# A change to a kernel

A Trainium2 kernel in raw Bass. Each change is traced through the code before it is run; then its result is given, and at the end why.

## The inputs

From the reference program:

~~~python
kernel_name = 'mk_adaln_d1_jaxref_r8_9651f8'
~~~

The reference program's inputs, by name, type and shape:

~~~text
L0_attn_x: float32 [16, 256, 128]
L0_attn_Wq: float32 [128, 128]
L0_attn_bq: float32 [128]
L0_attn_Wk: float32 [128, 128]
L0_attn_bk: float32 [128]
L0_attn_Wv: float32 [128, 128]
L0_attn_bv: float32 [128]
L0_attn_Wo: float32 [128, 128]
L0_attn_bo: float32 [128]
L0_attn_W1: float32 [128, 512]
L0_attn_b1: float32 [512]
L0_attn_W2: float32 [512, 128]
L0_attn_b2: float32 [128]
L0_attn_g1: float32 [128]
L0_attn_beta1: float32 [128]
L0_attn_g2: float32 [128]
L0_attn_beta2: float32 [128]
L0_ffn_W_r: float32 [128, 128]
L0_ffn_W_k: float32 [128, 128]
L0_ffn_W_v: float32 [128, 128]
L0_ffn_mu_r: float32 [128]
L0_ffn_mu_k: float32 [128]
L0_c: float32 [16, 128]
L0_wmod: float32 [128, 768]
~~~

## The kernel

This version passes the check below. Parts that the changes do not touch are left out, as marked.

~~~python
from contextlib import ExitStack
import numpy as np
import concourse.bass as bass
from concourse import mybir
F32 = mybir.dt.float32
BF16 = mybir.dt.bfloat16
ALU = mybir.AluOpType
ACT = mybir.ActivationFunctionType
S, L, D = 16, 256, 128
NC = L // 128
H, DH = 16, 8
FF = 4
# ... lines 13 to 19 stand in the diff
    with ExitStack() as ctx:
        def sb(name, shape, dt=F32):
            return ctx.enter_context(nc.sbuf_tensor(name, shape, dt))
        def sem(name):
            return ctx.enter_context(nc.semaphore(name))
        banks = [ctx.enter_context(nc.psum_tensor(f"bank{i}", [128, 512], F32)) for i in range(8)]
        wq, wk, wv, wo = (sb(n, [128, D]) for n in ("wq", "wk", "wv", "wo"))
        w1 = sb("w1", [128, FF * 128])
        w2 = sb("w2", [128, FF, D])
        wmod = sb("wmod", [128, 6 * D])
        mix_w = sb("mix_w", [128, 3, D])
        mix_wT = sb("mix_wT", [128, 3 * D])
# ... lines 32 to 46 stand in the diff
        gate_sign = sb("gate_sign", [S, 2, D])
        gate_pos = sb("gate_pos", [S, 2, D])
        gate_size = sb("gate_size", [S, 2, D])
        gates = sb("gates", [S, 2, D])
        mod_rows = sb("mod_rows", [S, 4, D])
# ... lines 52 to 60 left out
        x_all = sb("x_all", [128, S * NC, D])
        bv_row = [sb(f"bv_row{p}", [128, D]) for p in range(2)]
        gm_rows = [sb(f"gm_rows{p}", [128, 3, D]) for p in range(2)]
        n1 = [sb(f"n1_{p}", [128, NC, D]) for p in range(2)]
        hT = [sb(f"hT{p}", [128, L]) for p in range(2)]
        exp_k = sb("exp_k", [128, NC, D])
        k_sb = sb("k_sb", [128, NC, D])
        exp_q = sb("exp_q", [128, L])
        qT = sb("qT", [128, L])
        a_sb = sb("a_sb", [128, D + 1])
        wv_mod = sb("wv_mod", [128, D])
        ksum = a_sb[:, D:D + 1]
        kv_raw = sb("kv_raw", [128, D])
        kvs = sb("kvs", [128, D + H])
        den = sb("den", [128, NC, H])
        rden = sb("rden", [128, NC, H])
        att = sb("att", [128, NC, D])
        attT = sb("attT", [128, L])
        ny = sb("ny", [128, NC, D])
        x1T = sb("x1T", [128, L])
        hid = sb("hid", [128, FF, L])
        z1 = sb("z1", [128, NC, D])
# ... lines 83 to 92 stand in the diff
        wv_gate = sb("wv_gate", [128, D])
# ... lines 94 to 103 stand in the diff
        row_loaded, bias_loaded, rows_stored = map(sem, ("row_loaded", "bias_loaded", "rows_stored"))
        bv_in = [sem(f"bv_in{p}") for p in range(2)]
        gm_in = [sem(f"gm_in{p}") for p in range(2)]
# ... lines 107 to 125 stand in the diff
        out_dram = out.rearrange("s (c p) d -> s p c d", p=128)
        def chunked(bank):
            return bank[:, 0:NC * D].rearrange("p (c d) -> p c d", c=NC)
        def steps(eng, step):
            for t in range(STEPS_DEEP + 1):
                step(0, t)
            with eng.Fori(STEPS_DEEP // 2, S // 2 - 1) as j:
                for off in (1, 2):
# ... lines 134 to 139 stand in the diff
            if isinstance(count, int):
                count = min(count, most)
                if count <= 0:
                    return
            eng.wait_ge(signal, count)
        block = ctx.enter_context(nc.Block())
        @block.sync
        def _(sp):
            sp.dma_start(x_all[:, 0:NC, :], x_dram[:, 0:NC, :]).then_inc(x_in[0], 16)
# ... lines 149 to 151 left out
            sp.dma_start(x_all[:, NC:2 * NC, :], x_dram[:, NC:2 * NC, :]).then_inc(x_in[1], 16)
            sp.dma_start(wv[:, :], a["Wv"]).then_inc(wvo_loaded, 16)
            sp.dma_start(wo[:, :], a["Wo"]).then_inc(wvo_loaded, 16)
            sp.dma_start(x_all[:, 2 * NC:4 * NC, :], x_dram[:, 2 * NC:4 * NC, :]).then_inc(x_in[2], 16)
# ... lines 156 to 159 left out
            sp.dma_start(x_all[:, 4 * NC:, :], x_dram[:, 4 * NC:, :]).then_inc(x_in[3], 16)
            sp.wait_ge(dve_setup, 8)
            sp.dma_start(scratch, mod_rows[:, :, :]).then_inc(rows_stored, 16)
            sp.wait_ge(rows_stored, 16)
            def load_bv(j, off):
# ... lines 165 to 167 left out
                need(sp, kvr_ok, s - 1)
                sp.dma_start(bv_row[p][:, :], scratch[bass.ds(s, 1), BV_ROW, :].broadcast_to([128, D])).then_inc(bv_in[p], 16)
            def load_gm(j, off):
# ... lines 171 to 173 left out
                need(sp, wvg_ok, s - 1)
                sp.dma_start(gm_rows[p][:, :, :],
                             scratch[bass.ds(s, 1), G_ROW:, :].broadcast_to([128, 3, D])).then_inc(gm_in[p], 16)
            def store(j, off):
# ... lines 178 to 180 left out
                need(sp, out_ok, s + 1)
                sp.dma_start(out_dram[bass.ds(s, 1), :, :, :].squeeze(0), out_sb[:, :, :]).then_inc(stored, 16)
# ... lines 183 to 188 left out
            sp.wait_ge(stored, 16 * S)
        @block.scalar
        def _(act):
# ... lines 192 to 195 left out
            for i, name in enumerate(("bk", "bq", "bo", "b2")):
                act.dma_start(bias3[:, i, :], a[name].rearrange("(a d) -> a d", a=1).broadcast_to([3, D])).then_inc(bias_loaded, 16)
            for i, name in enumerate(("g2", "beta2", "bv")):
                act.dma_start(row_in[:, i, :], a[name].rearrange("(a d) -> a d", a=1).broadcast_to([S, D])).then_inc(row_loaded, 16)
            act.wait_ge(pe_setup, 1)
            nc.scalar.activation(tanh_c[:, :], banks[0][:, 0:S], ACT.Tanh, scale=0.5).then_inc(act_setup, 1)
            act.wait_ge(pe_setup, 2)
            nc.scalar.activation(vec_cols[:, :], banks[5][:, 0:8], ACT.Copy).then_inc(act_setup, 1)
            act.wait_ge(pe_setup, 6)
            nc.scalar.activation(mix_wT[:, :], banks[7][:, 0:3 * D], ACT.Copy).then_inc(act_setup, 1)
            act.wait_ge(act_setup, 2)
            def col(i):
# ... lines 208 to 234 stand in the diff
                        if f == 2:
                            need(act, w1b_mm, sd + 1)
                        last = nc.scalar.activation(hid[:, f, :], banks[7 if f < 2 else 6][:, (f % 2) * L:(f % 2 + 1) * L],
# ... lines 238 to 256 stand in the diff
            nc.gpsimd.memset(ident[:, :], 0.0).then_inc(const_pool, 1)
            nc.gpsimd.memset(headmask[:, :, :], 1.0).then_inc(const_pool, 1)
            pool.wait_ge(const_pool, 2)
            nc.gpsimd.affine_select(out=ident[:, :], in_=ident[:, :], compare_op=ALU.not_equal, fill=1.0, base=0,
                                    pattern=[[-1, 128]], channel_multiplier=1).then_inc(const_pool, 1)
            nc.gpsimd.affine_select(out=headmask[:, :, :], in_=headmask[:, :, :], compare_op=ALU.is_ge, fill=0.0,
                                    base=0, pattern=[[-DH, H], [0, DH]], channel_multiplier=1).then_inc(const_pool, 1)
            pool.wait_ge(const_pool, 4)
# ... lines 265 to 277 stand in the diff
                if live(j, off - 4):
                    need(pool, stored, 16 * se, 16 * S)
                    need(pool, prod_ok, se + 1)
                    nc.gpsimd.tensor_tensor(out_sb[:, :, :], x2[off % 2][:, :, :], prod[:, :, :],
# ... lines 282 to 298 stand in the diff
                    nc.gpsimd.tensor_tensor(xb[:, :, :], x_all[:, bass.ds(NC * sd, NC), :],
# ... lines 300 to 315 stand in the diff
        def _(dve):
# ... lines 317 to 348 stand in the diff
            dve.wait_ge(const_pool, 5)
            nc.vector.tensor_scalar(bias3[:, 0:2, :], bias3[:, 0:2, :], 1.0, None, ALU.add).then_inc(parts, 1)
            dve.wait_ge(parts, 1)
            nc.vector.tensor_copy(part_hi[:, :, :], bias3[:, :, :]).then_inc(parts, 1)
            dve.wait_ge(parts, 2)
            nc.vector.tensor_tensor(rest1[:, :, :], bias3[:, :, :], part_hi[:, :, :], ALU.subtract).then_inc(parts, 1)
            dve.wait_ge(parts, 3)
            nc.vector.tensor_copy(part_mid[:, :, :], rest1[:, :, :]).then_inc(parts, 1)
            dve.wait_ge(parts, 4)
            nc.vector.tensor_tensor(rest2[:, :, :], rest1[:, :, :], part_mid[:, :, :], ALU.subtract).then_inc(parts, 1)
            dve.wait_ge(parts, 5)
            nc.vector.tensor_copy(part_lo[:, :, :], rest2[:, :, :]).then_inc(parts, 1)
            nc.vector.tensor_scalar(pick1[:, :, :], part_hi[:, :, :], ident[0:3, 0:1], None, ALU.mult).then_inc(parts, 1)
            dve.wait_ge(parts, 7)
            nc.vector.scalar_tensor_tensor(pick2[:, :, :], part_mid[:, :, :], ident[0:3, 1:2], pick1[:, :, :], ALU.mult,
                                           ALU.add).then_inc(parts, 1)
            dve.wait_ge(parts, 8)
# ... lines 366 to 373 stand in the diff
                raw = banks[2][0:S, 0:2 * D].rearrange("p (k d) -> p k d", k=2)
                nc.vector.tensor_scalar(gate_sign[:, :, :], raw, 0.0, 2.0, ALU.is_ge, ALU.mult)
                nc.vector.tensor_scalar(gate_pos[:, :, :], raw, 0.25, None, ALU.max).then_inc(dve_setup, 1)
                dve.wait_ge(dve_setup, 4)
                nc.vector.scalar_tensor_tensor(gate_size[:, :, :], raw, -1.0, gate_pos[:, :, :], ALU.mult,
                                               ALU.max).then_inc(dve_setup, 1)
                dve.wait_ge(dve_setup, 5)
                nc.vector.scalar_tensor_tensor(gates[:, :, :], gate_sign[:, :, :], -1.0, gate_size[:, :, :], ALU.add,
                                               ALU.mult).then_inc(dve_setup, 1)
                dve.wait_ge(dve_setup, 6)
                nc.vector.tensor_tensor(mod_rows[:, G_ROW, :], gates[:, 0, :], row_in[:, 0, :], ALU.mult)
                nc.vector.tensor_tensor(mod_rows[:, GB_ROW, :], gates[:, 0, :], row_in[:, 1, :], ALU.mult)
# ... lines 386 to 486 stand in the diff
            pe.wait_ge(const_pool, 5)
            pe.wait_ge(c_loaded, 16)
            nc.tensor.transpose(banks[0][:, 0:S], c_in[:, :], ident[0:S, 0:S]).then_inc(pe_setup, 1)
            pe.wait_ge(vec_loaded, 80)
            nc.tensor.transpose(banks[5][:, 0:8], vec_rows[:, :], ident[0:8, 0:8]).then_inc(pe_setup, 1)
            pe.wait_ge(dve_setup, 2)
            pe.wait_ge(wmod_loaded, 16)
            for i, chunk in enumerate((1, 4, 0, 3)):
                last = nc.tensor.matmul(banks[1][:, i * S:(i + 1) * S], wmod[:, chunk * D:(chunk + 1) * D], siluT[:, :],
                                        start=True, stop=True)
            last.then_inc(pe_setup, 1)
            for i, chunk in enumerate((2, 5)):
                last = nc.tensor.matmul(banks[2][0:S, i * D:(i + 1) * D], siluT[:, :], wmod[:, chunk * D:(chunk + 1) * D],
                                        start=True, stop=True)
# ... lines 501 to 507 stand in the diff
            last.then_inc(pe_setup, 1)
            pe.wait_ge(kq_loaded, 32)
            pe.wait_ge(w1_loaded, 16)
            pe.wait_ge(w2_loaded, 16)
            pe.wait_ge(parts, 9)
            pe.wait_ge(act_setup, 3)
            wrT, wkT = mix_wT[:, 0:D], mix_wT[:, D:2 * D]
            def transpose_in(bank, tile, signal):
                for c in range(NC):
                    last = nc.tensor.transpose(bank[:, c * 128:(c + 1) * 128], tile[:, c, :], ident[:, :])
                last.then_inc(signal, 1)
            def bias_into(bank, i):
                nc.tensor.matmul(chunked(bank), ones3[:, 0:128], bias_parts[:, i:i + 1, :].broadcast_to([3, NC, D]),
                                 start=True, stop=False)
            def residual_into(bank, tileT, c):
                return nc.tensor.matmul(bank[:, c * D:(c + 1) * D], tileT[:, c * 128:(c + 1) * 128], ident[:, :],
                                        start=False, stop=False, is_transpose=RES_TRANSPOSE)
            def feed_forward_out(f0, f1):
                for f in range(f0, f1):
                    for c in range(NC):
                        last = nc.tensor.matmul(banks[6][:, c * D:(c + 1) * D], hid[:, f, c * 128:(c + 1) * 128], w2[:, f, :],
                                                start=False, stop=(f == FF - 1 and c == NC - 1))
                return last
            def step(j, off):
                t = 2 * j + off
                sa, sb_, sd, sc, se = t, t - 1, t - 2, t - 3, t - 4
                if live(j, off):
# ... lines 535 to 552 stand in the diff
                    need(pe, wvg_ok, se + 1)
                    need(pe, kvr_ok, se + 4)
                    for c in range(NC):
                        last = nc.tensor.matmul(banks[3][:, c * D:(c + 1) * D], ksqT[:, c * 128:(c + 1) * 128], wv_gate[:, :],
                                                start=True, stop=True)
                    last.then_inc(v_mm, 1)
                if live(j, off):
                    need(pe, hT_ok, sa + 1)
                    need(pe, k_ok, sa)
                    bias_into(banks[4], 0)
                    for c in range(NC):
                        last = nc.tensor.matmul(banks[4][:, c * D:(c + 1) * D], hT[off % 2][:, c * 128:(c + 1) * 128],
                                                wk[:, :], start=False, stop=(c == NC - 1))
                    last.then_inc(k_mm, 1)
                    need(pe, q_ok, sa)
                    need(pe, tanh_ok, sa - 3)
# ... lines 569 to 577 stand in the diff
                    need(pe, reluk_ok, sd - 1)
                    for f in range(2):
                        last = nc.tensor.matmul(banks[7][:, f * L:(f + 1) * L], w1[:, f * 128:(f + 1) * 128], x1T[:, :],
                                                start=True, stop=True)
                    last.then_inc(w1a_mm, 1)
                    need(pe, z1_ok, sd)
                    for f in range(2):
# ... lines 585 to 602 stand in the diff
                        need(pe, prod_ok, se + 1)
                    else:
                        need(pe, kvr_ok, sa)
                    for c in range(NC):
                        nc.tensor.matmul(banks[3][:, 0:D], n1[off % 2][:, c, :], k_sb[:, c, :], start=(c == 0),
                                         stop=(c == NC - 1))
                    for c in range(NC):
# ... lines 610 to 615 stand in the diff
                    for c in range(NC):
                        residual_into(banks[6], x1T, c)
                    feed_forward_out(0, 2)
                if live(j, off):
                    need(pe, a_ok, sa + 1)
                    need(pe, wvm_ok, sa + 1)
                    nc.tensor.matmul(banks[3][:, 0:D], a_sb[:, 0:D], wv_mod[:, :], start=True, stop=True).then_inc(kv_mm, 1)
                if live(j, off - 2):
# ... lines 624 to 636 stand in the diff
_INS = {f"L0_attn_{n}": n for n in _NAMES}
_INS |= {f"L0_ffn_{n}": n for n in ("W_r", "W_k", "W_v", "mu_r", "mu_k")}
_INS |= {"L0_c": "c", "L0_wmod": "wmod"}
def kernel(**inputs):
# ... lines 641 to 644 left out
    for name, short in _INS.items():
        arr = np.ascontiguousarray(inputs[name])
        arrays[f"in_{name}"] = arr
        aps[short] = nc.dram_tensor(f"in_{name}", arr.shape, mybir.dt.from_np(arr.dtype), kind="ExternalInput").ap()
    out = nc.dram_tensor("out", (S, L, D), F32, kind="ExternalOutput").ap()
    scratch = nc.dram_tensor("mod_rows_dram", (S, 4, D), F32, kind="Internal").ap()
# ... lines 651 to 653 left out
~~~

## The check

Each version is built for the chip and then run in the instruction-level simulator with its race detector on. The run must end, and the outputs must be finite and agree with the reference within bounds. A version can fail by a data race, a semaphore race, a deadlock, NaN or inf, wrong values, a read of memory that it has not written, or a refusal by the build. The simulator fills memory that was never written with NaN and refuses most reads of bytes that still belong to an earlier tile. The race detector takes semaphore waits and drains, with what follows from them, as order. Queue order serves between TensorE's matmuls and transposes, except in the row-tile case below; on another engine it does not order a compute instruction's write after an earlier compute instruction's read, whatever the distance. It also counts as data races, when nothing orders them, two engines on one PSUM bank and 32-partition quadrant, reads included; two matmuls from different row tiles of one tiling mode into one bank and quadrant; and two Pool instructions in which different Q7 cores both read or both write the same 16 partitions, the cores being counted from each operand's start partition. A wait on an engine's compute instruction covers its earlier compute instructions. Most reads of SBUF or PSUM bytes last written under another tensor's name are refused, padding included.

## Change 1, to the kernel above

~~~diff
--- before.py
+++ after.py
@@ -13,7 +13,7 @@
 EPS_ATTN = 1e-6
 EPS_LN = 1e-5
 STEPS_DEEP = 4
-CA, CB, SA, SB = range(4)
+CA, CB, SA, SB, MOVE, KEEP, FIRST, KINDS = 0, 1, 2, 3, 4, 6, 8, 10
 BV_ROW, G_ROW, GB_ROW, GATE_ROW = range(4)
 ROWS = ("bq", "g1", "beta1", "b1", "mu_r", "mu_k")
 def build(nc, a, out, scratch):
@@ -32,15 +32,15 @@
         ident = sb("ident", [128, 128])
         ones = sb("ones", [128, 1])
         headmask = sb("headmask", [128, H, DH])
-        power = sb("power", [128, NC])
-        eps = sb("eps", [128, NC])
+        power = sb("power", [128, 3 * NC])
+        eps = sb("eps", [128, 3 * NC])
         ones3 = sb("ones3", [3, L], BF16)
         neg1 = sb("neg1", [128, 1])
         c_in = sb("c_in", [S, D])
         tanh_c = sb("tanh_c", [128, S])
         silu2 = sb("silu2", [128, S])
         siluT = sb("siluT", [128, S])
-        modT = sb("modT", [128, 4 * S])
+        modT = sb("modT", [128, KINDS, S])
         vec_rows = sb("vec_rows", [8, 128])
         vec_cols = sb("vec_cols", [128, 8])
         row_in = sb("row_in", [S, 3, D])
@@ -83,10 +83,8 @@
         xb = sb("xb", [128, NC, D])
         x2 = [sb(f"x2_{p}", [128, NC, D]) for p in range(2)]
         n3 = sb("n3", [128, NC, D])
-        h2T = sb("h2T", [128, 1 + L])
-        diff = sb("diff", [128, L])
-        xrT = sb("xrT", [128, L])
-        xkT = sb("xkT", [128, L])
+        keepT = sb("keepT", [128, 2, L])
+        mixT = sb("mixT", [128, 2, L])
         tanh_r = sb("tanh_r", [128, NC, D])
         relu_k = sb("relu_k", [128, L])
         ksqT = sb("ksqT", [128, L])
@@ -94,10 +92,11 @@
         prod = sb("prod", [128, NC, D])
         out_sb = sb("out_sb", [128, NC, D])
         NORMS = ("n1", "ny", "z", "n3")
-        stats = {n: sb(f"stats_{n}", [128, NC, 6]) for n in NORMS}
-        mv = {n: sb(f"mv_{n}", [128, NC, 2]) for n in NORMS}
-        vare = {n: sb(f"vare_{n}", [128, NC]) for n in NORMS}
-        rstd = {n: sb(f"rstd_{n}", [128, NC]) for n in NORMS}
+        chunks = {"n1": S * NC, "ny": NC, "z": NC, "n3": NC}
+        stats = {n: sb(f"stats_{n}", [128, chunks[n], 6]) for n in NORMS}
+        mv = {n: sb(f"mv_{n}", [128, chunks[n], 2]) for n in NORMS}
+        vare = {n: sb(f"vare_{n}", [128, chunks[n]]) for n in NORMS}
+        rstd = {n: sb(f"rstd_{n}", [128, chunks[n]]) for n in NORMS}
         x_in = [sem(f"x_in{i}") for i in range(4)]
         c_loaded, wmod_loaded, vec_loaded, kq_loaded = map(sem, ("c_loaded", "wmod_loaded", "vec_loaded", "kq_loaded"))
         wvo_loaded, w1_loaded, w2_loaded, mix_loaded = map(sem, ("wvo_loaded", "w1_loaded", "w2_loaded", "mix_loaded"))
@@ -107,19 +106,19 @@
         stored = sem("stored")
         const_pool, const_dve = sem("const_pool"), sem("const_dve")
         pe_setup, act_setup, dve_setup = sem("pe_setup"), sem("act_setup"), sem("dve_setup")
-        parts = sem("parts")
+        parts, shift_cols = sem("parts"), sem("shift_cols")
         (hT_mm, u_mm, x1T_mm, v_mm, k_mm, q_mm, attT_mm, w1a_mm, w1b_mm, h2T_mm, y_mm, aks_mm, z_mm, r_mm,
          kk_mm, kv_mm) = map(sem, ("hT_mm u_mm x1T_mm v_mm k_mm q_mm attT_mm w1a_mm w1b_mm h2T_mm y_mm aks_mm "
                                    "z_mm r_mm kk_mm kv_mm").split())
-        (hT_ok, x1T_ok, expk_ok, expq_ok, attT_ok, hida_ok, hidb_ok, h2T_ok, a_ok, tanh_ok, reluk_ok) = map(
-            sem, "hT_ok x1T_ok expk_ok expq_ok attT_ok hida_ok hidb_ok h2T_ok a_ok tanh_ok reluk_ok".split())
-        (n1_ok, ny_ok, n3_ok, k_ok, q_ok, wvm_ok, kvr_ok, den_ok, rden_ok, att_ok, z1_ok, x2_ok, mix_ok,
-         prod_ok) = map(sem, ("n1_ok ny_ok n3_ok k_ok q_ok wvm_ok kvr_ok den_ok rden_ok att_ok z1_ok x2_ok mix_ok "
+        (hT_ok, x1T_ok, wvm_ok, expk_ok, expq_ok, attT_ok, hida_ok, hidb_ok, keep_ok, a_ok, tanh_ok, reluk_ok, ksq_ok) = map(
+            sem, ("hT_ok x1T_ok wvm_ok expk_ok expq_ok attT_ok hida_ok hidb_ok keep_ok a_ok tanh_ok reluk_ok "
+                 "ksq_ok").split())
+        (n1_ok, ny_ok, n3_ok, k_ok, q_ok, kvr_ok, den_ok, rden_ok, att_ok, z1_ok, x2_ok, mix_ok,
+         prod_ok) = map(sem, ("n1_ok ny_ok n3_ok k_ok q_ok kvr_ok den_ok rden_ok att_ok z1_ok x2_ok mix_ok "
                               "prod_ok").split())
         stats_ok = {n: sem(f"stats_ok_{n}") for n in NORMS}
         mv_ok = {n: sem(f"mv_ok_{n}") for n in NORMS}
-        s16_ok, kv_ok, xb_ok, diff_ok, ksq_ok, wvg_ok, out_ok = map(
-            sem, "s16_ok kv_ok xb_ok diff_ok ksq_ok wvg_ok out_ok".split())
+        s16_ok, kv_ok, xb_ok, wvg_ok, out_ok = map(sem, "s16_ok kv_ok xb_ok wvg_ok out_ok".split())
         vare_ok = {n: sem(f"vare_ok_{n}") for n in NORMS}
         rstd_ok = {n: sem(f"rstd_ok_{n}") for n in NORMS}
         x_dram = a["x"].rearrange("s (c p) d -> p (s c) d", p=128)
@@ -134,6 +133,7 @@
                     step(j, off)
             for t in range(S - 1, S + STEPS_DEEP):
                 step(0, t)
+        batches = [(0, 1), (1, 4), (4, 7), (7, 10), (10, 13), (13, 16)]
         def live(j, off):
             return not isinstance(j, int) or 0 <= off < S
         def need(eng, signal, count, most=S):
@@ -208,27 +208,29 @@
                 return vec_cols[:, i:i + 1]
             g1_col, beta1_col = col(0), col(1)
             act.wait_ge(dve_setup, 3)
+            act.wait_ge(shift_cols, 2)
+            act.wait_ge(wvo_loaded, 32)
+            def mod_col(kind, s):
+                return modT[:, kind, bass.ds(s, 1)]
             def step(j, off):
                 t = 2 * j + off
                 sa, sb_, sd, sc = t, t - 1, t - 2, t - 3
                 if live(j, off):
                     need(act, y_mm, sa - 1)
+                    need(act, kv_mm, sa)
                     need(act, hT_mm, sa + 1)
-                    nc.scalar.activation(hT[off % 2][:, :], banks[0][:, 0:L], ACT.Identity,
-                                         scale=modT[:, bass.ds(CA * S + t, 1)],
-                                         bias=modT[:, bass.ds(SA * S + t, 1)]).then_inc(hT_ok, 1)
+                    nc.scalar.activation(hT[off % 2][:, :], banks[0][:, 0:L], ACT.Identity, scale=mod_col(CA, sa),
+                                         bias=mod_col(SA, sa)).then_inc(hT_ok, 1)
                 if live(j, off - 2):
                     need(act, x1T_mm, sd + 1)
                     nc.scalar.activation(x1T[:, :], banks[2][:, 0:L], ACT.Identity, scale=g1_col,
                                          bias=beta1_col).then_inc(x1T_ok, 1)
                 if live(j, off):
+                    nc.scalar.activation(wv_mod[:, :], wv[:, :], ACT.Copy, scale=mod_col(CA, sa)).then_inc(wvm_ok, 1)
                     need(act, k_mm, sa + 1)
                     nc.scalar.activation(exp_k[:, :, :], chunked(banks[4]), ACT.Exp, bias=neg1[:, :]).then_inc(expk_ok, 1)
                     need(act, q_mm, sa + 1)
                     nc.scalar.activation(exp_q[:, :], banks[5][:, 0:L], ACT.Exp, bias=neg1[:, :]).then_inc(expq_ok, 1)
-                if live(j, off - 1):
-                    need(act, attT_mm, sb_ + 1)
-                    nc.scalar.activation(attT[:, :], banks[0][:, 0:L], ACT.Copy).then_inc(attT_ok, 1)
                 if live(j, off - 2):
                     need(act, w1a_mm, sd + 1)
                     for f in range(FF):
@@ -238,19 +240,26 @@
                                                     ACT.Relu, bias=col(4 + f))
                         if f % 2:
                             last.then_inc(hidb_ok if f == 3 else hida_ok, 1)
-                if live(j, off - 3):
-                    need(act, h2T_mm, sc + 1)
-                    nc.scalar.activation(h2T[:, 1:1 + L], banks[2][:, 0:L], ACT.Identity,
-                                         scale=modT[:, bass.ds(CB * S + sc, 1)],
-                                         bias=modT[:, bass.ds(SB * S + sc, 1)]).then_inc(h2T_ok, 1)
+                if live(j, off - 1):
+                    need(act, attT_mm, sb_ + 1)
+                    nc.scalar.activation(attT[:, :], banks[0][:, 0:L], ACT.Copy).then_inc(attT_ok, 1)
                 if live(j, off):
                     need(act, aks_mm, sa + 1)
                     nc.scalar.activation(a_sb[:, :], banks[3][:, 0:D + 1], ACT.Copy).then_inc(a_ok, 1)
                 if live(j, off - 3):
+                    need(act, mix_ok, sc)
+                    need(act, h2T_mm, sc + 1)
+                    nc.scalar.activation(keepT[:, :, 0:1], modT[:, FIRST:FIRST + 2, bass.ds(sc, 1)], ACT.Copy)
+                    for i in range(2):
+                        last = nc.scalar.activation(keepT[:, i, 1:L], banks[2][:, 0:L - 1], ACT.Identity,
+                                                    scale=mod_col(KEEP + i, sc), bias=mod_col(SB, sc))
+                    last.then_inc(keep_ok, 1)
+                    need(act, kk_mm, sc + 1)
+                    nc.scalar.activation(relu_k[:, :], banks[7][:, 0:L], ACT.Relu).then_inc(reluk_ok, 1)
+                    need(act, reluk_ok, sc + 1)
+                    nc.scalar.activation(ksqT[:, :], relu_k[:, :], ACT.Square).then_inc(ksq_ok, 1)
                     need(act, r_mm, sc + 1)
                     nc.scalar.activation(tanh_r[:, :, :], chunked(banks[5]), ACT.Tanh, scale=0.5).then_inc(tanh_ok, 1)
-                    need(act, kk_mm, sc + 1)
-                    nc.scalar.activation(relu_k[:, :], banks[7][:, 0:L], ACT.Relu).then_inc(reluk_ok, 1)
             steps(act, step)
         @block.gpsimd
         def _(pool):
@@ -265,13 +274,19 @@
             nc.gpsimd.affine_select(out=headmask[:, :, :], in_=headmask[:, :, :], compare_op=ALU.is_ge, fill=0.0,
                                     base=DH - 1, pattern=[[DH, H], [0, DH]], channel_multiplier=-1).then_inc(const_pool, 1)
             pool.wait_ge(const_pool, 5)
-            pool.wait_ge(const_dve, 6)
-            def norm_scale(name, count):
+            pool.wait_ge(const_dve, 5)
+            def norm_scale(name, count, first=0, last=NC):
+                n = last - first
                 need(pool, mv_ok[name], count)
-                nc.gpsimd.tensor_tensor(vare[name][:, :], mv[name][:, :, 1], eps[:, :], ALU.add).then_inc(vare_ok[name], 1)
+                nc.gpsimd.tensor_tensor(vare[name][:, first:last], mv[name][:, first:last, 1], eps[:, 0:n],
+                                        ALU.add).then_inc(vare_ok[name], 1)
                 need(pool, vare_ok[name], count)
-                nc.gpsimd.tensor_tensor(rstd[name][:, :], vare[name][:, :], power[:, :], ALU.pow).then_inc(rstd_ok[name], 1)
-            norm_scale("n1", 1)
+                nc.gpsimd.tensor_tensor(rstd[name][:, first:last], vare[name][:, first:last], power[:, 0:n],
+                                        ALU.pow).then_inc(rstd_ok[name], 1)
+            def batch_scale(i):
+                norm_scale("n1", i + 1, NC * batches[i][0], NC * batches[i][1])
+            batch_scale(0)
+            batch_scale(1)
             def step(j, off):
                 t = 2 * j + off
                 sa, sb_, sd, sc, se = t, t - 1, t - 2, t - 3, t - 4
@@ -282,17 +297,6 @@
                                             ALU.add).then_inc(out_ok, 1)
                 if live(j, off - 3):
                     norm_scale("n3", sc + 1)
-                if live(j, off + 1):
-                    norm_scale("n1", sa + 2)
-                if live(j, off - 3):
-                    need(pool, h2T_ok, sc + 1)
-                    nc.gpsimd.tensor_tensor(diff[:, :], h2T[:, 1:1 + L], h2T[:, 0:L], ALU.subtract).then_inc(diff_ok, 1)
-                if live(j, off - 1):
-                    norm_scale("ny", sb_ + 1)
-                if live(j, off):
-                    need(pool, a_ok, sa + 1)
-                    nc.gpsimd.tensor_tensor(kvs[:, D:D + H], headmask[:, :, 0], ksum[:, 0:1].broadcast_to([128, H]),
-                                            ALU.mult).then_inc(s16_ok, 1)
                 if live(j, off - 2):
                     need(pool, x2_ok, sd)
                     need(pool, gm_in[off % 2], 16 * (j + (off - 2) // 2 + 1), 16 * S)
@@ -300,16 +304,23 @@
                                             gm_rows[off % 2][:, GB_ROW - 1:GB_ROW, :].broadcast_to([128, NC, D]),
                                             ALU.add).then_inc(xb_ok, 1)
                 if live(j, off):
+                    need(pool, a_ok, sa + 1)
+                    nc.gpsimd.tensor_tensor(kvs[:, D:D + H], headmask[:, :, 0], ksum.broadcast_to([128, H]),
+                                            ALU.mult).then_inc(s16_ok, 1)
+                if isinstance(j, int) and t < 4:
+                    batch_scale(2 + t)
+                if live(j, off - 1):
+                    norm_scale("ny", sb_ + 1)
+                if live(j, off - 3):
+                    need(pool, v_mm, sc)
+                    nc.gpsimd.tensor_tensor(wv_gate[:, :], mix_wT[:, 2 * D:3 * D], gm_rows[(off - 3) % 2][:, GATE_ROW - 1, :],
+                                            ALU.mult).then_inc(wvg_ok, 1)
+                if live(j, off):
                     need(pool, kvr_ok, sa + 1)
                     nc.gpsimd.tensor_tensor(kvs[:, 0:D], kv_raw[:, :], headmask[:, :, :].rearrange("p h d -> p (h d)"),
                                             ALU.mult).then_inc(kv_ok, 1)
                 if live(j, off - 2):
                     norm_scale("z", sd + 1)
-                if live(j, off - 3):
-                    need(pool, reluk_ok, sc + 1)
-                    nc.gpsimd.tensor_tensor(ksqT[:, :], relu_k[:, :], relu_k[:, :], ALU.mult).then_inc(ksq_ok, 1)
-                    nc.gpsimd.tensor_tensor(wv_gate[:, :], mix_wT[:, 2 * D:3 * D], gm_rows[(off - 3) % 2][:, GATE_ROW - 1, :],
-                                            ALU.mult).then_inc(wvg_ok, 1)
             pool.wait_ge(act_setup, 3)
             steps(pool, step)
         @block.vector
@@ -317,32 +328,39 @@
             nc.vector.memset(ones[:, :], 1.0).then_inc(const_dve, 1)
             nc.vector.memset(neg1[:, :], -1.0).then_inc(const_dve, 1)
             nc.vector.memset(ones3[:, :], 1.0).then_inc(const_dve, 1)
-            nc.vector.memset(h2T[:, 0:1], 0.0).then_inc(const_dve, 1)
             nc.vector.memset(eps[:, :], EPS_LN).then_inc(const_dve, 1)
             nc.vector.memset(power[:, :], -0.5).then_inc(const_dve, 1)
-            def norm_stats(name, source):
-                for c in range(NC):
-                    last = nc.vector.bn_stats(stats[name][:, c, :], source(c))
-                last.then_inc(stats_ok[name], 1)
-            def norm_mv(name):
-                for c in range(NC):
-                    last = nc.vector.bn_aggr(mv[name][:, c, :], stats[name][:, c, :])
-                last.then_inc(mv_ok[name], 1)
+            def norm_stats(name, source, first=0, last=NC):
+                for c in range(first, last):
+                    ins = nc.vector.bn_stats(stats[name][:, c, :], source(c))
+                ins.then_inc(stats_ok[name], 1)
+            def norm_mv(name, first=0, last=NC):
+                for c in range(first, last):
+                    ins = nc.vector.bn_aggr(mv[name][:, c, :], stats[name][:, c, :])
+                ins.then_inc(mv_ok[name], 1)
             def normalise(name, dest, source, count, signal):
                 need(dve, rstd_ok[name], count)
                 for c in range(NC):
                     last = nc.vector.tensor_scalar(dest[:, c, :], source(c), mv[name][:, c, 0:1], rstd[name][:, c:c + 1],
                                                    ALU.subtract, ALU.mult)
                 last.then_inc(signal, 1)
-            def x_chunk(j, off):
-                return lambda c: x_all[:, bass.ds(NC * (2 * j + off) + c, 1), :].squeeze(1)
+            def batch_stats(i):
+                first, last = NC * batches[i][0], NC * batches[i][1]
+                norm_stats("n1", lambda c: x_all[:, c, :], first, last)
+                dve.wait_ge(stats_ok["n1"], i + 1)
+                norm_mv("n1", first, last)
+            def normalise_x(j, off):
+                for c in range(NC):
+                    at = bass.ds(NC * (2 * j + off) + c, 1)
+                    last = nc.vector.tensor_scalar(n1[off % 2][:, c, :], x_all[:, at, :].squeeze(1),
+                                                   mv["n1"][:, at, 0], rstd["n1"][:, at], ALU.subtract, ALU.mult)
+                last.then_inc(n1_ok, 1)
             dve.wait_ge(x_in[0], 16)
-            norm_stats("n1", x_chunk(0, 0))
-            dve.wait_ge(stats_ok["n1"], 1)
-            norm_mv("n1")
+            batch_stats(0)
             dve.wait_ge(act_setup, 1)
             nc.vector.scalar_tensor_tensor(silu2[:, :], tanh_c[:, :], 1.0, banks[0][:, 0:S], ALU.add, ALU.mult).then_inc(dve_setup, 1)
-            normalise("n1", n1[0], x_chunk(0, 0), 1, n1_ok)
+            dve.wait_ge(rstd_ok["n1"], 1)
+            normalise_x(0, 0)
             dve.wait_ge(dve_setup, 1)
             nc.vector.tensor_scalar(siluT[:, :], silu2[:, :], 0.5, None, ALU.mult).then_inc(dve_setup, 1)
             dve.wait_ge(bias_loaded, 64)
@@ -366,8 +384,9 @@
             nc.vector.scalar_tensor_tensor(bias_parts[:, :, :], part_lo[:, :, :], ident[0:3, 2:3], pick2[:, :, :], ALU.mult,
                                            ALU.add).then_inc(parts, 1)
             dve.wait_ge(pe_setup, 3)
-            nc.vector.tensor_scalar(modT[:, 0:2 * S], banks[1][:, 0:2 * S], 1.0, None, ALU.add)
-            nc.vector.tensor_copy(modT[:, 2 * S:4 * S], banks[1][:, 2 * S:4 * S]).then_inc(dve_setup, 1)
+            raw_cols = banks[1][:, 0:4 * S].rearrange("p (k s) -> p k s", k=4)
+            nc.vector.tensor_scalar(modT[:, CA:CB + 1, :], raw_cols[:, CA:CB + 1, :], 1.0, None, ALU.add)
+            nc.vector.tensor_copy(modT[:, SA:SB + 1, :], raw_cols[:, SA:SB + 1, :]).then_inc(dve_setup, 1)
             def gate_rows():
                 dve.wait_ge(pe_setup, 4)
                 dve.wait_ge(row_loaded, 48)
@@ -386,101 +405,113 @@
                 nc.vector.tensor_scalar(mod_rows[:, GATE_ROW, :], gates[:, 1, :], 0.5, None, ALU.mult).then_inc(dve_setup, 1)
                 dve.wait_ge(pe_setup, 5)
                 nc.vector.tensor_tensor(mod_rows[:, BV_ROW, :], banks[3][0:S, 0:D], row_in[:, 2, :], ALU.add).then_inc(dve_setup, 1)
+            def shift_columns():
+                dve.wait_ge(act_setup, 2)
+                dve.wait_ge(dve_setup, 3)
+                for i in range(2):
+                    mu = vec_cols[:, 2 + i:3 + i]
+                    nc.vector.tensor_scalar(modT[:, FIRST + i, :], modT[:, SB, :], mu, None, ALU.mult)
+                    last = nc.vector.tensor_scalar(modT[:, MOVE + i, :], modT[:, CB, :], mu, None, ALU.mult)
+                last.then_inc(shift_cols, 1)
+                dve.wait_ge(shift_cols, 1)
+                nc.vector.tensor_tensor(modT[:, KEEP:KEEP + 2, :], modT[:, CB:CB + 1, :].broadcast_to([128, 2, S]),
+                                        modT[:, MOVE:MOVE + 2, :], ALU.subtract).then_inc(shift_cols, 1)
             gate_rows()
+            shift_columns()
+            dve.wait_ge(x_in[1], 16)
+            dve.wait_ge(x_in[2], 16)
+            batch_stats(1)
             def step(j, off):
                 t = 2 * j + off
-                sa, sb_, sd, sc, se = t, t - 1, t - 2, t - 3, t - 4
+                sa, sb_, sc, sd, se = t, t - 1, t - 3, t - 2, t - 4
                 u = banks[1][:, 0:NC * (D + H)].rearrange("p (c e) -> p c e", c=NC)
                 y = chunked(banks[1])
                 z = chunked(banks[6])
+                x2_c = x2[(off - 3) % 2]
                 if live(j, off - 3):
                     need(dve, rstd_ok["z"], sc + 1)
                     for c in range(NC):
                         last = nc.vector.scalar_tensor_tensor(z1[:, c, :], z[:, c, :], mv["z"][:, c, 0:1],
                                                               gm_rows[(off - 3) % 2][:, G_ROW - 1, :], ALU.subtract, ALU.mult)
                     last.then_inc(z1_ok, 1)
+                    need(dve, xb_ok, sc + 1)
+                    need(dve, out_ok, sc - 1)
+                    need(dve, z1_ok, sc + 1)
+                    for c in range(NC):
+                        last = nc.vector.scalar_tensor_tensor(x2_c[:, c, :], z1[:, c, :], rstd["z"][:, c:c + 1],
+                                                              xb[:, c, :], ALU.mult, ALU.add)
+                    last.then_inc(x2_ok, 1)
+                if live(j, off):
+                    need(dve, expk_ok, sa + 1)
+                    nc.vector.scalar_tensor_tensor(k_sb[:, :, :], exp_k[:, :, :], 1.0, chunked(banks[4]), ALU.min,
+                                                   ALU.max).then_inc(k_ok, 1)
+                if live(j, off - 3):
+                    need(dve, x2_ok, sc + 1)
+                    norm_stats("n3", lambda c: x2_c[:, c, :])
+                    need(dve, stats_ok["n3"], sc + 1)
                 if live(j, off - 1):
                     need(dve, u_mm, sb_ + 1)
                     nc.vector.tensor_scalar(den[:, :, :], u[:, :, D:D + H], EPS_ATTN, None, ALU.add).then_inc(den_ok, 1)
                 if live(j, off - 3):
-                    need(dve, z1_ok, sc + 1)
-                    need(dve, xb_ok, sc + 1)
-                    need(dve, out_ok, sc - 1)
-                    for c in range(NC):
-                        last = nc.vector.scalar_tensor_tensor(x2[(off - 3) % 2][:, c, :], z1[:, c, :], rstd["z"][:, c:c + 1],
-                                                              xb[:, c, :], ALU.mult, ALU.add)
-                    last.then_inc(x2_ok, 1)
+                    norm_mv("n3")
                 if live(j, off - 1):
                     need(dve, den_ok, sb_ + 1)
                     nc.vector.reciprocal(rden[:, :, :], den[:, :, :]).then_inc(rden_ok, 1)
+                if live(j, off):
+                    need(dve, expq_ok, sa + 1)
+                    nc.vector.scalar_tensor_tensor(qT[:, :], exp_q[:, :], 1.0, banks[5][:, 0:L], ALU.min,
+                                                   ALU.max).then_inc(q_ok, 1)
+                if live(j, off - 1):
                     need(dve, rden_ok, sb_ + 1)
                     for c in range(NC):
                         last = nc.vector.tensor_tensor(att[:, c, :].rearrange("p (h d) -> p h d", h=H),
                                                        u[:, c, 0:D].rearrange("p (h d) -> p h d", h=H),
                                                        rden[:, c, :].unsqueeze(2).broadcast_to([128, H, DH]), ALU.mult)
                     last.then_inc(att_ok, 1)
-                if live(j, off - 3):
-                    need(dve, x2_ok, sc + 1)
-                    norm_stats("n3", lambda c: x2[(off - 3) % 2][:, c, :])
-                    need(dve, stats_ok["n3"], sc + 1)
                 if live(j, off - 4):
                     need(dve, v_mm, se + 1)
+                    need(dve, tanh_ok, se + 1)
                     need(dve, out_ok, se)
                     nc.vector.scalar_tensor_tensor(prod[:, :, :], tanh_r[:, :, :], 1.0, chunked(banks[3]), ALU.add,
                                                    ALU.mult).then_inc(prod_ok, 1)
                 if live(j, off - 3):
-                    norm_mv("n3")
-                if live(j, off + 1):
-                    if isinstance(j, int) and off < 4:
-                        dve.wait_ge(x_in[(1, 2, 2, 3)[off]], 16)
-                    norm_stats("n1", x_chunk(j, off + 1))
-                    need(dve, stats_ok["n1"], sa + 2)
-                if live(j, off):
-                    need(dve, expk_ok, sa + 1)
-                    nc.vector.scalar_tensor_tensor(k_sb[:, :, :], exp_k[:, :, :], 1.0, chunked(banks[4]), ALU.min,
-                                                   ALU.max).then_inc(k_ok, 1)
-                if live(j, off + 1):
-                    norm_mv("n1")
-                if live(j, off - 3):
                     need(dve, h2T_mm, sc)
-                    normalise("n3", n3, lambda c: x2[(off - 3) % 2][:, c, :], sc + 1, n3_ok)
-                if live(j, off):
-                    need(dve, expq_ok, sa + 1)
-                    nc.vector.scalar_tensor_tensor(qT[:, :], exp_q[:, :], 1.0, banks[5][:, 0:L], ALU.min,
-                                                   ALU.max).then_inc(q_ok, 1)
-                    need(dve, kv_mm, sa)
-                    nc.vector.tensor_scalar(wv_mod[:, :], wv[:, :], modT[:, bass.ds(CA * S + t, 1)], None,
-                                            ALU.mult).then_inc(wvm_ok, 1)
+                    normalise("n3", n3, lambda c: x2_c[:, c, :], sc + 1, n3_ok)
+                if isinstance(j, int) and t < 4:
+                    if t == 0:
+                        dve.wait_ge(x_in[3], 16)
+                    batch_stats(2 + t)
                 if live(j, off - 1):
                     need(dve, y_mm, sb_ + 1)
                     norm_stats("ny", lambda c: y[:, c, :])
                     need(dve, stats_ok["ny"], sb_ + 1)
                 if live(j, off + 1):
                     need(dve, aks_mm, sa)
-                    normalise("n1", n1[(off + 1) % 2], x_chunk(j, off + 1), sa + 2, n1_ok)
+                    if isinstance(j, int) and t < 5:
+                        dve.wait_ge(rstd_ok["n1"], (2, 2, 2, 3, 6)[t])
+                    normalise_x(j, off + 1)
                 if live(j, off - 1):
                     norm_mv("ny")
+                if live(j, off - 3):
+                    need(dve, keep_ok, sc + 1)
+                    for i in range(2):
+                        last = nc.vector.scalar_tensor_tensor(mixT[:, i, :], banks[2][:, 0:L], modT[:, MOVE + i, bass.ds(sc, 1)],
+                                                              keepT[:, i, :], ALU.mult, ALU.add)
+                    last.then_inc(mix_ok, 1)
                 if live(j, off - 1):
                     normalise("ny", ny, lambda c: y[:, c, :], sb_ + 1, ny_ok)
-                if live(j, off - 3):
-                    need(dve, diff_ok, sc + 1)
-                    nc.vector.scalar_tensor_tensor(xrT[:, :], diff[:, :], vec_cols[:, 2:3], h2T[:, 0:L], ALU.mult, ALU.add)
-                    nc.vector.scalar_tensor_tensor(xkT[:, :], diff[:, :], vec_cols[:, 3:4], h2T[:, 0:L], ALU.mult,
-                                                   ALU.add).then_inc(mix_ok, 1)
                 if live(j, off - 2):
                     need(dve, z_mm, sd + 1)
                     norm_stats("z", lambda c: z[:, c, :])
                     need(dve, stats_ok["z"], sd + 1)
                 if live(j, off):
-                    need(dve, kv_mm, sa + 1)
                     need(dve, a_ok, sa + 1)
                     need(dve, bv_in[off % 2], 16 * (j + off // 2 + 1), 16 * S)
-                    nc.vector.scalar_tensor_tensor(kv_raw[:, :], bv_row[off % 2][:, :], ksum[:, 0:1], banks[3][:, 0:D],
+                    need(dve, kv_mm, sa + 1)
+                    nc.vector.scalar_tensor_tensor(kv_raw[:, :], bv_row[off % 2][:, :], ksum, banks[3][:, 0:D],
                                                    ALU.mult, ALU.add).then_inc(kvr_ok, 1)
                 if live(j, off - 2):
                     norm_mv("z")
-            dve.wait_ge(act_setup, 2)
-            dve.wait_ge(wvo_loaded, 32)
             steps(dve, step)
         @block.tensor
         def _(pe):
@@ -501,7 +532,7 @@
             last.then_inc(pe_setup, 1)
             pe.wait_ge(dve_setup, 3)
             pe.wait_ge(wvo_loaded, 32)
-            nc.tensor.matmul(banks[3][0:S, 0:D], modT[:, SA * S:(SA + 1) * S], wv[:, :], start=True, stop=True).then_inc(pe_setup, 1)
+            nc.tensor.matmul(banks[3][0:S, 0:D], modT[:, SA, :], wv[:, :], start=True, stop=True).then_inc(pe_setup, 1)
             pe.wait_ge(mix_loaded, 48)
             for i in range(3):
                 last = nc.tensor.transpose(banks[7][:, i * D:(i + 1) * D], mix_w[:, i, :], ident[:, :])
@@ -535,18 +566,9 @@
                     need(pe, n1_ok, sa + 1)
                     need(pe, attT_ok, sa - 1)
                     transpose_in(banks[0], n1[off % 2], hT_mm)
-                if live(j, off - 1):
-                    need(pe, q_ok, sb_ + 1)
-                    need(pe, s16_ok, sb_ + 1)
-                    need(pe, kv_ok, sb_ + 1)
-                    need(pe, ny_ok, sb_)
-                    for c in range(NC):
-                        last = nc.tensor.matmul(banks[1][:, c * (D + H):(c + 1) * (D + H)], qT[:, c * 128:(c + 1) * 128],
-                                                kvs[:, :], start=True, stop=True)
-                    last.then_inc(u_mm, 1)
                 if live(j, off - 2):
                     need(pe, ny_ok, sd + 1)
-                    need(pe, h2T_ok, sd - 1)
+                    need(pe, mix_ok, sd - 1)
                     transpose_in(banks[2], ny, x1T_mm)
                 if live(j, off - 4):
                     need(pe, ksq_ok, se + 1)
@@ -569,9 +591,14 @@
                     nc.tensor.matmul(banks[5][:, 0:L], bias_parts[:, 1, :], ones3[:, :], start=True, stop=False)
                     nc.tensor.matmul(banks[5][:, 0:L], wq[:, :], hT[off % 2][:, :], start=False, stop=True).then_inc(q_mm, 1)
                 if live(j, off - 1):
-                    need(pe, att_ok, sb_ + 1)
-                    need(pe, hT_ok, sb_ + 2)
-                    transpose_in(banks[0], att, attT_mm)
+                    need(pe, s16_ok, sb_ + 1)
+                    need(pe, kv_ok, sb_ + 1)
+                    need(pe, q_ok, sb_ + 1)
+                    need(pe, ny_ok, sb_)
+                    for c in range(NC):
+                        last = nc.tensor.matmul(banks[1][:, c * (D + H):(c + 1) * (D + H)], qT[:, c * 128:(c + 1) * 128],
+                                                kvs[:, :], start=True, stop=True)
+                    last.then_inc(u_mm, 1)
                 if live(j, off - 2):
                     need(pe, x1T_ok, sd + 1)
                     need(pe, hida_ok, sd)
@@ -585,18 +612,10 @@
                         last = nc.tensor.matmul(banks[6][:, f * L:(f + 1) * L], w1[:, (2 + f) * 128:(3 + f) * 128],
                                                 x1T[:, :], start=True, stop=True)
                     last.then_inc(w1b_mm, 1)
-                if live(j, off - 3):
-                    need(pe, n3_ok, sc + 1)
-                    need(pe, x1T_ok, sc + 2)
-                    transpose_in(banks[2], n3, h2T_mm)
-                if live(j, off - 1):
-                    need(pe, attT_ok, sb_ + 1)
-                    bias_into(banks[1], 2)
-                    for c in range(NC):
-                        residual_into(banks[1], hT[(off - 1) % 2], c)
-                        last = nc.tensor.matmul(banks[1][:, c * D:(c + 1) * D], attT[:, c * 128:(c + 1) * 128], wo[:, :],
-                                                start=False, stop=(c == NC - 1))
-                    last.then_inc(y_mm, 1)
+                if live(j, off - 1):
+                    need(pe, att_ok, sb_ + 1)
+                    need(pe, hT_ok, sb_ + 2)
+                    transpose_in(banks[0], att, attT_mm)
                 if live(j, off):
                     need(pe, k_ok, sa + 1)
                     if live(j, off - 4):
@@ -610,6 +629,18 @@
                         last = nc.tensor.matmul(banks[3][:, D:D + 1], k_sb[:, c, :], ones[:, :], start=(c == 0),
                                                 stop=(c == NC - 1))
                     last.then_inc(aks_mm, 1)
+                if live(j, off - 1):
+                    need(pe, attT_ok, sb_ + 1)
+                    bias_into(banks[1], 2)
+                    for c in range(NC):
+                        residual_into(banks[1], hT[(off - 1) % 2], c)
+                        last = nc.tensor.matmul(banks[1][:, c * D:(c + 1) * D], attT[:, c * 128:(c + 1) * 128], wo[:, :],
+                                                start=False, stop=(c == NC - 1))
+                    last.then_inc(y_mm, 1)
+                if live(j, off - 3):
+                    need(pe, n3_ok, sc + 1)
+                    need(pe, x1T_ok, sc + 2)
+                    transpose_in(banks[2], n3, h2T_mm)
                 if live(j, off - 2):
                     need(pe, hidb_ok, sd + 1)
                     bias_into(banks[6], 3)
@@ -624,13 +655,13 @@
                     feed_forward_out(2, FF).then_inc(z_mm, 1)
                 if live(j, off - 3):
                     need(pe, mix_ok, sc + 1)
+                    need(pe, hida_ok, sc + 2)
+                    nc.tensor.matmul(banks[7][:, 0:L], wkT, mixT[:, 1, :], start=True, stop=True).then_inc(kk_mm, 1)
                     need(pe, q_ok, sc + 4)
                     for c in range(NC):
-                        last = nc.tensor.matmul(banks[5][:, c * D:(c + 1) * D], xrT[:, c * 128:(c + 1) * 128], wrT,
+                        last = nc.tensor.matmul(banks[5][:, c * D:(c + 1) * D], mixT[:, 0, c * 128:(c + 1) * 128], wrT,
                                                 start=True, stop=True)
                     last.then_inc(r_mm, 1)
-                    need(pe, hida_ok, sc + 2)
-                    nc.tensor.matmul(banks[7][:, 0:L], wkT, xkT[:, :], start=True, stop=True).then_inc(kk_mm, 1)
             steps(pe, step)
 RES_TRANSPOSE = True
 _NAMES = ("x", "Wq", "bq", "Wk", "bk", "Wv", "bv", "Wo", "bo", "W1", "b1", "W2", "b2", "g1", "beta1", "g2", "beta2")
~~~

### Trace

Step 1, hunks in order.
- Constants: MOVE, KEEP, FIRST and KINDS are added. `eps` and `power` grow to 6 columns; modT becomes [128,10,16].
- h2T, diff, xrT and xkT give way to keepT and mixT. The n1 statistics grow to 32 chunks.
- Semaphores: shift_cols and keep_ok arrive; h2T_ok and diff_ok go; wvm_ok and ksq_ok move to ACT.
- `batches` is new.
- ACT: makes wv_mod, keepT and ksqT; attT moves after hid.
- Pool: n1 scaling in batches; xb, s16 and wv_gate move; diff and square go.
- DVE: one memset goes; batch_stats, shift_columns and a reordered step arrive; mixT reads bank 2.
- PE: u moves after q, att transpose after w1b, y and h2T after aks, kk before r.

Step 2, constants and setup counts. Is a wait left on const_dve 6? DVE now has five memsets, and Pool waits `const_dve, 5`. ACT lines 192 to 195 are not printed. dve_setup still counts silu2 1, siluT 2, modT 3, gate rows to 8. shift_columns waits act_setup 2 (vec_cols) and dve_setup 3 (modT), writes kinds 8,4,9,5, increments to 1, waits, writes kinds 6 and 7, increments to 2. ACT waits `shift_cols, 2` before any step, and `wvo_loaded, 32` before reading wv.

Step 3, the algebra. Old mix is mu*h[l] + (1-mu)*h[l-1], with h = CB*x+SB. New: keep is CB(1-mu)*x[l-1]+SB, plus CB*mu*x[l]; the SB terms sum to SB. At column 0 the old value is mu*h[0]; FIRST = mu*SB plus CB*mu*x[0] agrees. Column 0 comes from modT, columns 1..255 from bank columns 0..254, so every keepT byte is written.

Step 4, batches. Batch 0 is sample 0 (x_in[0]); batch 1 is 1..3 (x_in[1], x_in[2]); batches 2..5 run at t=0..3 behind x_in[3], waited at t=0. The widest is 3 samples, 6 chunks, which fits eps[:, 0:6]. normalise_x at t=0,1,2 takes samples 1,2,3 at rstd_ok 2; t=3 takes sample 4 at 3; t=4 takes sample 5 at 6. The straight steps are 0..4, so the loop t=5..14 starts with all six ready. rstd_ok follows mv_ok, so the mv scalars are covered too. The slices are disjoint.

Step 5, can batches deadlock? At t=3 Pool's batch_scale(5) waits mv_ok 6. DVE reaches batch_stats(5) after z1, x2, k, att and normalise n3. Those need Pool only for the previous step's z, xb, s16 and kv, and for this step's n3 scaling, which stands before batch_scale. At setup, batch_scale(1) waits on DVE, which needs only PE and ACT setup and DMA loads by then. No cycle.

Step 6, bank 2. At t=10 PE's x1T transpose waits mix_ok sd-1 = 7, samples 0..6; sample 6 is mixed in DVE step 9. h2T for sample 7 waits x1T_ok 9, ACT's read of sample 8. ACT reads bank 2, then keep_ok, then DVE `need(dve, keep_ok, sc + 1)`: never two engines at once. keepT is rewritten after `need(act, mix_ok, sc)`. mixT is rewritten after keep_ok, which follows h2T_mm, behind last step's kk and r in the PE queue.

Step 7, u after q. Could DVE overwrite qT while u reads it? q_mm for sa now precedes u for sb, so expq_ok alone does not protect. DVE waits `u_mm, sb_ + 1` for den before the qT write, which closes it. kvs: Pool's s16 waits a_ok sa+1, after aks_mm, after u in queue; the kv write waits kvr_ok, later still. u into bank 1 waits ny_ok sb; y into bank 1 follows att_ok.

Step 8, a_sb and wv_mod. ACT waits kv_mm sa before rewriting either. DVE's ksum read of sample sa-1 is covered by PE's kvr_ok wait before aks; Pool's by s16_ok before u. k_sb is rewritten behind k_mm, which sits behind the previous aks. kv_raw is rewritten after kv_mm, behind the kv_ok wait at u.

Step 9, relu_k and ksqT on ACT. Relu for sc overwrites what ACT's own Square read one step before, and ACT queue order does not serve. PE's v waits ksq_ok se+1 = sc, then kk comes later, and ACT waits kk_mm sc+1: ordered. The same chain protects ksqT from v's read. Square itself waits reluk_ok.

Step 10, tanh_r in the tail. For t below 16 PE waits prod_ok before r. At t=16 that wait is skipped, since live(j, off) is false. Can tanh of sample 13 overwrite tanh_r while prod of sample 12 reads? r waits mix_ok 14; DVE's mix follows prod in the same step, and a wait on it covers prod. Bank 3 for v at t=17 is ordered by the same wait.

Step 11, wv_gate and gm_rows. The write waits v_mm sc, the previous reader. wvg_ok releases gm_rows to the DMA; formerly it came after reluk_ok. Is DVE's z1 read still covered? Pool's norm_scale("n3") in the same step waits mv_ok n3 sc+1, later than z1 on DVE; xb precedes on Pool itself. The unprinted sync lines are not judged.

Step 12, remaining buffers on DVE. mv n3 is rewritten after last step's keep_ok, which follows h2T_mm and so n3_ok. mv ny: u_mm follows ny_ok sb. att: u_mm follows the earlier transpose. z1: x2_ok is waited. x2: out_ok sc-1 and past h2T_mm. rden: last step's y_mm.

Step 13, deadlock in a middle step. PE: hT, x1T, v, k, q, u, w1a/b, att, aks, y, h2T, ff, kv, ff, kk, r. ACT: hT, x1T, wv_mod, exps, hid, attT, a, keep, relu, square, tanh. DVE: z1, x2, k, den, q, att, prod, n3, ny stats, n1, mix, ny, z stats, kv_raw. Pool: out, n3, xb, s16, ny, wvg, kv, z. Each wait names an item reachable earlier; mix waits keep, h2T and n3, all ahead of kk. Bank 7's kk waits hida_ok, and w1a waits reluk_ok sd-1, from the step before.

Step 14, legality. mixT has one PSUM input and one SBUF input. ACT Copy with a [128,1] scale: the Trainium skill says ACTIVATE takes pointer scale operands; no Copy exception is stated. Pool touches no PSUM. The space growth is about 1.3 KiB per partition.

Step 15, weighing. No fault was found. The riskiest changes are the qT write, closed by `need(dve, u_mm, sb_ + 1)`, and the tail reuse of tanh_r, closed by `need(pe, mix_ok, sc + 1)`. The forecast is a pass, with residual doubt over Copy's pointer scale and the unprinted lines.

Verdict before the run: it passes the check (chance of passing: 88 in 100).

### Result

The version passed the check.

## Why change 1 passed

A near version failed with a data race:

~~~text
RaceCondition: Single-core race (core 0)
READ(tanh_r) without proper synchronization with prior op WRITE(tanh_r) which is Activation instruction #259, but this READ is only synchronized with Activation instructions through #258.
Prior Instruction I-475 : ACT Activation wait:S[r_mm]>=13 out=[dt.float32@tanh_r_set:[[256, 128], [1, 256]]] in=[dt.float32@bank5_set:[[512, 128], [1, 256]], 0, 0.5, 0] func=ActivationFunctionType.Tanh  update:S[tanh_ok]++1
[cut]
~~~

From that version to this one:

~~~diff
--- before.py
+++ after.py
@@ -471,4 +471,5 @@
                 if live(j, off - 4):
                     need(dve, v_mm, se + 1)
+                    need(dve, tanh_ok, se + 1)
                     need(dve, out_ok, se)
                     nc.vector.scalar_tensor_tensor(prod[:, :, :], tanh_r[:, :, :], 1.0, chunked(banks[3]), ALU.add,
~~~

The easiest break is DVE's `prod` reading `tanh_r` in the tail. Before the change ACT issued tanh, then relu. Pool's square waited `reluk_ok` and PE's v matmul waited `ksq_ok`, so `v_mm` covered the tanh. Now ACT issues relu, Square with `ksq_ok`, then tanh, so `v_mm` reaches only the Square.

Up to t=15 another path still orders the read. In each step DVE waits `expk_ok, sa + 1` before `prod`, and that exp follows the previous step's tanh on ACT. At t=16 `live(j, off)` is false and the path is gone. The sample is se=12.

The near version lacked `need(dve, tanh_ok, se + 1)`. Its message names the Tanh that waited `r_mm>=13`, sample 12, as #259, with the read synchronized only through #258. By issue order #258 is likely sample 12's Square. The reading instruction's id is not printed; `prod` is the reader of `tanh_r` in the code.

The deciding rule, that a wait on an engine's compute instruction covers its earlier compute instructions, comes from the check's description; that it does not cover later ones matches the message.

On a chip. No chip run of this version is shown, and a pass in the simulator leaves that open.

The trace in hindsight. The forecast was right. The sweep of steps 2 to 13 found no fault, but it never asked who orders `prod`'s read after the tanh write. Step 10 looked at `tanh_r` in the tail only for the overwrite of sample 13 against the read of sample 12, and step 15 named other risks. Step 14 is false: "about 1.3 KiB per partition"; the printed shapes give 384 + 32 - 4 + 1200 = 1612 bytes, about 1.6 KiB. The pass settles, for this check, the doubt over Copy with a pointer scale. Steps 2 and 11 set unprinted lines aside and rested nothing on them.

To carry over. When instructions on one engine are reordered and an increment moves ahead of another write, check each reader that relied on that increment to cover the write. Repeat the check in the tail steps, where waits guarded by `live(j, off)` vanish.
